# A change to a kernel

A Trainium2 kernel in raw Bass. Each change is traced through the code before it is run; then its result is given, and at the end why.

## The inputs

The reference program's inputs, by name, type and shape:

~~~text
L0_attn_hidden_states: float32 [8, 512, 128]
L0_attn_attention_mask: float32 [4, 128]
L0_attn_rel_embeddings: float32 [64, 128]
L0_attn_Wq: float32 [128, 128]
L0_attn_bq: float32 [128]
L0_attn_Wk: float32 [128, 128]
L0_attn_bk: float32 [128]
L0_attn_Wv: float32 [128, 128]
L0_attn_bv: float32 [128]
L0_attn_Wo: float32 [128, 128]
L0_attn_bo: float32 [128]
L0_attn_ln_scale: float32 [128]
L0_attn_ln_bias: float32 [128]
L0_ffn_weight: float32 [128, 128]
L1_attn_Wz_f: float32 [128, 128]
L1_attn_bz_f: float32 [128]
L1_attn_Wh_f: float32 [128, 128]
L1_attn_bh_f: float32 [128]
L1_attn_Wz_b: float32 [128, 128]
L1_attn_bz_b: float32 [128]
L1_attn_Wh_b: float32 [128, 128]
L1_attn_bh_b: float32 [128]
L1_attn_W_out: float32 [256, 128]
L1_attn_b_out: float32 [128]
L1_ffn_w_router: float32 [128, 8]
L1_ffn_wi: float32 [8, 128, 512]
L1_ffn_wo: float32 [8, 512, 128]
L2_attn_context: float32 [2, 256, 96]
L2_attn_Wq: float32 [128, 1024]
L2_attn_Wk: float32 [96, 1024]
L2_attn_Wv: float32 [96, 1024]
L2_attn_Wout: float32 [1024, 128]
L2_attn_bout: float32 [128]
L2_ffn_W_r: float32 [128, 128]
L2_ffn_W_k: float32 [128, 128]
L2_ffn_W_v: float32 [128, 128]
L2_ffn_mu_r: float32 [128]
L2_ffn_mu_k: float32 [128]
L3_attn_qkv_w: float32 [384, 128]
L3_attn_qkv_b: float32 [384]
L3_attn_kn_g: float32 [8]
L3_attn_kn_b: float32 [8]
L3_attn_vn_g: float32 [8]
L3_attn_vn_b: float32 [8]
L3_attn_temperature: float32 [16, 1, 1]
L3_attn_attn_bias: float32 [16, 8, 8]
L3_attn_p1_w: float32 [128, 128]
L3_attn_p1_b: float32 [128]
L3_attn_p2_w: float32 [128, 128]
L3_attn_p2_b: float32 [128]
L3_ffn_norm_g: float32 [128]
L3_ffn_norm_b: float32 [128]
L3_ffn_slot_g: float32 [128]
L3_ffn_slot_b: float32 [128]
L3_ffn_scale: float32 [1]
L3_ffn_slot_embeds: float32 [16, 64, 128]
L3_ffn_Wg: float32 [16, 128, 256]
L3_ffn_bg: float32 [16, 256]
L3_ffn_Wu: float32 [16, 128, 256]
L3_ffn_bu: float32 [16, 256]
L3_ffn_Wd: float32 [16, 256, 128]
L3_ffn_bd: float32 [16, 128]
~~~

## The kernel

This version passes the check below. Parts that the changes do not touch are left out, as marked.

~~~python
import numpy as np
from contextlib import ExitStack
import concourse.bass as bass
from concourse import mybir
F32 = mybir.dt.float32
F32R = mybir.dt.float32r
BF = mybir.dt.bfloat16
ACT = mybir.ActivationFunctionType
ALU = mybir.AluOpType
AX = mybir.AxisListType
NB, NT, NH = 8, 32, 16
SEQ = 512
NBH = NB * NH
SLOTS = 6
FRAME_D = (0, 576, 256, 832)
ROW_D = 4 * 128 + 64
ROW = ROW_D + FRAME_D[3] + 192
BACK_D = ROW_D - 64
BACK = BACK_D + FRAME_D[3] + 192
QSZ = 2 * 16 * 48 * 512 + 16 * 12 * 512
# ... lines 21 to 33 left out
def constants():
# ... lines 35 to 61 left out
    pat = np.zeros((128, 3), np.float32)
    pat[54:57, 0] = 1
    pat[48:51, 1] = 1
    pat[51:54, 2] = 1
    c["pat"] = pat
    c["mask16"] = (i[:, None] % 16 == i[None, :16]).astype(np.float32)
# ... lines 68 to 72 left out
    def wait_ge(self, sem, value):
        if value > self.seen.get(sem.name, 0):
            self.seen[sem.name] = value
            self.e.wait_ge(sem, value)
# ... lines 77 to 81 left out
class Arena:
    def __init__(self, nc, ar, at):
        self.nc, self.ar, self.at, self.top, self.n = nc, ar, at, 0, 0
# ... lines 85 to 90 left out
    def take(self, *dims, rows=128):
        n = int(np.prod(dims))
        ap = self.ar[0:rows, self.top:self.top + n]
        self.top += -(-n // 8) * 8
        assert self.top <= self.ar.shape[1], self.top
        return self.view(ap, dims)
# ... lines 97 to 99 left out
    def rounded(self, name, *dims):
        n = int(np.prod(dims))
        t = self.nc.alloc_sbuf_tensor_at(name, [128, n], F32R, offset=self.at + 4 * self.top)
# ... lines 103 to 107 left out
def flat(ap):
    return ap.rearrange("p a b -> p (a b)")
def strided(ap, *dims):
    return bass.AP(ap.tensor, ap.offset, [ap.ap[0], *(list(d) for d in dims)])
def quarters(ap):
    return ap.rearrange("p (q c) -> p q c", q=4)
def mm(pe, out, lhsT, rhs, start, stop):
    return pe.e.matmul(out, lhsT, rhs, start=start, stop=stop)
# ... lines 116 to 119 left out
def act(ac, out, in_, func, bias=0.0, scale=1.0, accum=None):
    return ac.e.activation(out, in_, func, bias=bias, scale=scale, accum_out=accum)
def copy(ac, out, in_):
    return ac.e.activation(out, in_, ACT.Copy, bias=0.0, scale=1.0)
# ... lines 124 to 127 left out
def tt(en, out, in0, in1, op):
    return en.e.tensor_tensor(out, in0, in1, op)
# ... lines 130 to 134 left out
    return dv.e.tensor_reduce(out, in_, AX.X, ALU.max, negate=True)
# ... lines 136 to 142 left out
def add_least(dv, out, in0, in1, least):
    return dv.e.tensor_tensor_reduce(out, in0, in1, -1.0, 3.0e38, ALU.add, ALU.min, least)
# ... lines 145 to 160 left out
def program(nc, a, out):
    ctx = ExitStack()
    with ctx:
# ... lines 164 to 176 left out
        AR = sb("AR", [128, 40660])
        XNr = nc.alloc_sbuf_tensor_at("XNr", [128, NT, 128], F32R, offset=xn_at)
        XTr = nc.alloc_sbuf_tensor_at("XTr", [128, NT * 128], F32R, offset=xt_at)
        PS = ctx.enter_context(nc.psum_tensor("PS", [128, 8, 512], F32))
        scr = nc.dram_tensor("scr", [SLOTS, 128 * ROW], F32, kind="Internal").ap()
# ... lines 182 to 187 left out
        n_v, n_q, n_y, n_xd, n_xp, n_tr, n_xt = (sem("n_" + k) for k in ("v", "q", "y", "xd", "xp", "tr", "xt"))
# ... lines 189 to 242 left out
                norm_tr(pe, L, k, n_pool(k // 2), k)
        def tr(pe, out, in_):
            k = in_.shape[0]
            return pe.e.transpose(out, in_, ident[0:k, 0:k])
        A0 = Arena(nc, AR, ar_at)
        PTN = 6
        ptb = A0.take(PTN, 4, 512)
        wq, wk, wv, wo, sw = (A0.take(128) for _ in range(5))
        steps, window, bvt = A0.take(2, 128), A0.take(256), A0.take(128)
        colb, pat, mask16, far, gdif = A0.take(2), A0.take(3), A0.take(16), A0.take(2), A0.take(1)
        relT, oh, bkt = ptb[:, 0, 0, 0:64], ptb[0:64, 0, 1, 0:258], ptb[0:64, 0, 2, 0:128]
        posk, PGF, PGR = ptb[0:64, 1, 0, 0:128], ptb[:, 1, 1, 0:256], ptb[:, 1, 2, 0:256]
        PGS = ptb[:, 1, 3, 0:384].bitcast(BF).rearrange("p (a s) -> p a s", a=3)
        zero = flat(ptb[:, 2, :, :])
        PGO = A0.take16(2, 16, 128)
# ... lines 258 to 270 stand in the diff
        CW_ENDS, CW_MID = (0, 1536), (768, 1216)
        in_xn = 2 * BACK
# ... lines 273 to 279 stand in the diff
        RD = A0.take(4, 4)
        MX = A0.take(8)
        T1 = A0.take(4, 128)
        XR = A0.take(512)
        CTT = flat(T1)
        nst4 = A0.take(4, 6)
        lst, lmv, ly, lv, ltmp, loff = A0.take(4, 6), A0.take(4, 2), A0.take(4), A0.take(4), A0.take(4), A0.take(4)
        minus_half = A0.take(4)
        NT0 = dict(st=flat(PB[0].rearrange("p (a b) -> p a b", b=1))[:, 0:192].rearrange("p (a b) -> p a b", b=6),
                   mv=PB[1][:, 0:64].rearrange("p (a b) -> p a b", b=2),
                   y=PB[2][:, 0:32], v=PB[2][:, 64:96], tmp=PB[2][:, 128:160])
        B_PV, B_G, B_M = 5, 6, 7
        FIRST = {"q": 2, "k": 3, "v": 7, "far": 4, "g0": 6}
        def small_bank(what, b):
            return PS[:, B_M if b else FIRST.get(what, B_M), :]
        def band_bank(n, x):
            return PS[:, 4 if n < 2 and x else B_G, :]
# ... lines 297 to 299 left out
        G_AT.update({4 * n - 16 + 2 * x: (n, x) for n in range(6, NBH) for x in range(2)})
        CORR_AT = {0: (2, 1), 1: (3, 0), 2: (3, 1), 3: (4, 0), 4: (4, 1), 5: (5, 0), 6: (5, 1), 7: (6, 0), 8: (6, 1)}
        CORR_AT.update({4 * n - 18 + 2 * x: (n, x) for n in range(7, NBH) for x in range(2)})
        WRITE_AT = {1: 2, 3: 3, 5: 4}
        WRITE_AT.update({4 * n - 13: n for n in range(5, NBH)})
        READ_AT = {3: 2}
        READ_AT.update({4 * n - 7: n for n in range(3, NBH)})
        TMP0 = (XR, flat(T1), CT[:, :, :, :, :].rearrange("p a b c d -> p (a b c d)"))
# ... lines 308 to 311 left out
        sgn, set_mm, set_dv, set_ac, sel_ok, pg_w, pg_r = (sem("set_" + k) for k in ("sgn", "mm", "dv", "ac", "sel", "pgw", "pgr"))
        s_mm, s_mx, s_ex, t_mm, to_a = (sem("l0_" + k) for k in ("s_mm", "s_mx", "s_ex", "t_mm", "to_a"))
        g_mm, g_o, p_cr, p_w = (sem("l0_" + k) for k in ("g_mm", "g_o", "p_cr", "p_w"))
# ... lines 315 to 321 left out
        wr = [sem(f"l0_wr{k}") for k in range(2)]
        rd = [sem(f"l0_rd{k}") for k in range(3)]
        STEPS0 = 4 * NBH + 28
        AHEAD = {"q": 1, "k": 3, "far": 13, "g0": 22, "v": 51}
        XF_OUT = {2: "q", 4: "k", 14: "far", 23: "g0"}
        SPLIT_AT = 5
        HEADS = (33, 47, 62)
        ENDS = [{"heads": 17, "ct": 19, "mo": 29, "sw": 31, "stats": (34, 36, 38, 40), "var": 42, "root": 42, "scale": 46,
                 "norm": (47, 48, 49, 50), "sum": 51, "last": (58, 58, 60, 60), "lastvar": 62}] * NB
        ENDS += [{"heads": 14, "ct": 16, "mo": 18, "stats": (19, 19, 19, 19), "var": 19, "root": 19, "scale": 20, "norm": (20, 20, 20, 20),
                  "sw": 19, "sum": 21, "last": (22, 22, 22, 22), "lastvar": 22}]
        def small(u):
# ... lines 334 to 337 left out
            if b + 1 < NB:
                uses += [(k, b + 1, 0) for k, at in AHEAD.items() if r == at]
# ... lines 340 to 342 left out
        order = [(k, 0, 0) for k in ("q", "k", "v", "far", "g0")]
        for u in range(STEPS0):
            order += small(u)
        number, emptied, n_ac, n_dv = {}, [], 0, 0
        for i, use in enumerate(order):
            number[use] = i
            if use[0] in ("q", "k", "far", "g0", "ct"):
                n_ac += 1
                emptied.append((m_ac, n_ac))
# ... lines 352 to 357 stand in the diff
            en.wait_ge(opu[G % 2], 32 * (G // 2 + 1))
        def l0_pe(pe):
            pe.wait_ge(ld_pos, 80)
            mm(pe, PS[0:64, 7, 0:128], relT, wk, True, True).then_inc(set_mm, 1)
            pe.wait_ge(set_dv, 1)
            mm(pe, PS[:, 6, 0:256], posk, oh[:, 0:256], True, True)
            mm(pe, PS[:, 6, 256:258], posk, oh[:, 256:258], True, True).then_inc(set_mm, 1)
            def bank(use):
                what, b, _ = use
                i = number[use]
                if i >= 5:
                    pe.wait_ge(*emptied[i - 1])
                return small_bank(what, b)
            def small_mm(use):
                what, b, g = use
                ps = bank(use)
                if what in ("q", "k"):
                    ins = mm(pe, ps, wq if what == "q" else wk, XT[:, b * SEQ:b * SEQ + SEQ], True, True)
                elif what == "far":
                    pe.wait_ge(*emptied[number["q", b, 0]])
# ... lines 378 to 388 stand in the diff
                        ins = mm(pe, ps[:, q * 128:q * 128 + 128], XT[:, i * 128:i * 128 + 128], wv, True, True)
                elif what == "heads":
                    pe.wait_ge(os_c, 4 * b + g + 1)
                    for q in range(4):
                        ins = tr(pe, ps[:, q * 128:q * 128 + 128], OS[:, q * 128:q * 128 + 128])
                elif what == "ct":
                    pe.wait_ge(*emptied[number["heads", b, 3]])
                    for q in range(4):
                        ins = tr(pe, ps[:, q * 128:q * 128 + 128], CT[:, q, :, :, :].rearrange("p g h d -> p (g h d)"))
                elif what == "mo":
                    pe.wait_ge(*emptied[number["ct", b, 0]])
                    for q in range(4):
                        i = b * 4 + q
                        band(ps[:, q * 128:q * 128 + 128], XT[:, i * 128:i * 128 + 128], ident, True)
                        ins = add(ps[:, q * 128:q * 128 + 128], CTT[:, q * 128:q * 128 + 128], wo, True)
                else:
                    pe.wait_ge(sgn, 1)
                    for q in range(4):
                        i = b * 4 + q
                        ins = mm(pe, ps[:, q * 128:q * 128 + 128], XT[:, i * 128:i * 128 + 128], sw, True, True)
                ins.then_inc(m_mm, 1)
            def g_of(n, x):
                G, hh = divmod(n, 4)
                loaded(pe, G)
                if n >= 2:
                    pe.wait_ge(g_o, 2 * n + x)
                elif n:
                    pe.wait_ge(g_o, x + 1)
                for q in range(4):
                    ins = mm(pe, band_bank(n, x)[:, q * 128:q * 128 + 128], OP[G % OPN][x][:, hh, q * 128:q * 128 + 128],
                             PGO[:, x, n % 16, :], True, True)
                ins.then_inc(g_mm, 1)
            def scores(v):
                n, ib = divmod(v, 4)
                G, hh = divmod(n, 4)
                (OQ, OL), OU = OP[G % OPN], OPU[G % 2]
                S = PS[:, v % 3, :]
# ... lines 426 to 432 stand in the diff
                if ib == 0:
                    band(S[:, 128:256], frame(n, 1, -64, 64), ident, False)
                elif ib == 3:
                    band(S[:, 256:384], frame(n, 2, 192, 320), ident, False)
                else:
                    beside = S[:, 128 * ib - 64:128 * ib]
                    band(strided(beside, (192, 2), (1, 64)), frame(n, ib - 1, 192, 320), halves_swapped, False)
                far_step = 128 * ib + 64
                add(S[:, 0:far_step], q, OL[:, hh, 0:far_step], True)
                add(S[:, far_step:512], q, OU[:, hh, far_step:512], True).then_inc(s_mm, 1)
            def frame(n, f, lo, hi):
                at = BACK_D + FRAME_D[f]
                return CD[n % 3][:, at + lo:at + hi]
# ... lines 446 to 449 left out
            def p_tr(v):
                T = PS[:, 3 + v % 2, :]
                pe.wait_ge(s_ex, v + 1)
                if v >= 2:
                    pe.wait_ge(to_a, v - 1)
                for jb in range(4):
                    ins = tr(pe, T[:, jb * 128:jb * 128 + 128], PB[v % PBN][:, jb * 128:jb * 128 + 128])
                ins.then_inc(t_mm, 1)
            def pv(G, jb):
                b, g = divmod(G, 4)
                OB = PS[:, B_PV, :]
                if jb == 0:
                    pe.wait_ge(to_a, 16 * G + 16)
                    pe.wait_ge(*emptied[number["v", b, 0]])
                    if G:
                        pe.wait_ge(os_c, G)
                for hh in range(4):
                    ins = mm(pe, OB[32 * hh:32 * hh + 9, :], VA[b % 2][:, jb, g * 4 + hh, :], ptb[:, (4 * G + hh) % PTN, jb, :],
# ... lines 468 to 472 left out
            for j in range(4):
                ins = tr(pe, PS[:, 0, j * 128:j * 128 + 128], XN[:, j, :])
            ins.then_inc(n_tr, 1)
            pe.wait_ge(ld[0], 9 * 16)
            pe.wait_ge(set_dv, 4)
            pe.wait_ge(n_xt, 1)
# ... lines 479 to 489 stand in the diff
            for n in range(2):
                g_of(n, 0)
                g_of(n, 1)
                for k in (4 + 2 * n, 5 + 2 * n):
                    pe.wait_ge(n_xt, k - 3)
                    norm_tr(pe, 0, k, 4, k % 4)
            pe.wait_ge(n_xt, 8)
            pe.wait_ge(*emptied[number["v", 0, 0]])
            for u in range(STEPS0):
# ... lines 499 to 506 stand in the diff
                    small_mm(use)
                G, r = divmod(u - 21, 16)
                if 0 <= G < 4 * NB and r in (0, 2, 4, 6):
                    pv(G, r // 2)
        def l0_dv(dv):
# ... lines 512 to 522 left out
            def split(k, half):
                P, x, tmp = PARTS[k], XF[:, k, :], TMP0[k]
# ... lines 525 to 530 left out
            dv.e.memset(zero, 0.0).then_inc(dv_init, 1)
# ... lines 532 to 539 left out
            dv.e.tensor_copy(far, PS[:, 6, 256:258]).then_inc(set_dv, 1)
# ... lines 541 to 550 left out
            ts(dv, colb[:, 0:1], colb[:, 0:1], SC, None, ALU.mult).then_inc(set_dv, 1)
# ... lines 552 to 554 left out
            dv.step(dv.e.memset(SELF, 0.0))
            dv.settle()
            for x in range(2):
                for y in range(2):
                    dv.step(ts(dv, SEL[:, x, :, y], mask16, far[:, y:y + 1], None, ALU.mult))
            dv.step(tt(dv, gdif, far[:, 0:1], far[:, 1:2], ALU.subtract))
            dv.settle()
            dv.step(ts(dv, SEL[:, 1], SEL[:, 1], SC, None, ALU.mult))
            dv.step(ts(dv, SELD[:, 0], mask16, gdif, None, ALU.mult))
            dv.settle()
            ts(dv, SELD[:, 1], SELD[:, 0], SC, None, ALU.mult).then_inc(sel_ok, 1)
# ... lines 566 to 577 left out
            def v_out(b):
                dv.wait_ge(m_mm, number["v", b, 0] + 1)
                dv.wait_ge(po_init, VA_0)
                if b >= 2:
                    dv.wait_ge(pv_mm, 4 * (b - 1))
                tt(dv, VA[b % 2][:, :, :, 0:8], small_bank("v", b).rearrange("p (q h d) -> p q h d", q=4, h=16),
                   bc(bvt.rearrange("p (h d) -> p h d", h=16).unsqueeze(1), [128, 4, 16, 8]), ALU.add).then_inc(m_dv, 1)
            def g_out(n, x):
                dv.wait_ge(g_mm, 2 * n + x + 1)
# ... lines 587 to 600 stand in the diff
                ends = CW_ENDS[n % 2]
                at = (ends, CW_MID[0] - 64, CW_MID[1] - 192, ends + 192)[ib]
                dv.wait_ge(s_mm, v + 1)
# ... lines 604 to 610 stand in the diff
                dv.settle()
                dv.step(dv.e.reciprocal(RD, ps[:, :, :, 8]))
                dv.settle()
                if b and g == 0:
                    dv.wait_ge(m_mm, number["ct", b - 1, 0] + 1)
                tt(dv, CT[:, :, g, :, :], ps[:, :, :, 0:8], bc(RD.unsqueeze(3), [128, 4, 4, 8]), ALU.mult).then_inc(m_dv, 1)
            def mo_out(b):
                dv.wait_ge(m_mm, number["mo", b, 0] + 1)
                dv.wait_ge(ld_end, 4 * 16)
                tt(dv, T1, quarters(PS[:, B_M, :]), bc(bot.unsqueeze(1), [128, 4, 128]), ALU.add).then_inc(m_dv, 1)
            def tail(b, r):
                at, xs = ENDS[b + 1], slice(b * 4, b * 4 + 4)
                for q in range(4):
                    if r == at["stats"][q]:
                        dv.wait_ge(*emptied[number["mo", b, 0]])
                        dv.step(dv.e.bn_stats(lst[:, q, :], T1[:, q, :]))
                if r == at["var"]:
# ... lines 628 to 633 left out
                if r == at["scale"]:
# ... lines 635 to 639 left out
                if r == at["sw"] + 1:
                    dv.wait_ge(m_mm, number["sw", b, 0] + 1)
                    tt(dv, X[:, xs, :], quarters(PS[:, B_M, :]), X[:, xs, :], ALU.add).then_inc(m_dv, 1)
                for q in range(4):
                    if r == at["last"][q]:
                        dv.wait_ge(t1_ok, b + 1)
                        dv.step(dv.e.bn_stats(nst4[:, q, :], X[:, 4 * b + q, :]))
                if r == at["lastvar"]:
# ... lines 648 to 658 left out
            for u in range(STEPS0 + 1):
                n, ib = divmod(u, 4)
                b, r = divmod(u, 64)
                if 0 <= u - 1 < 4 * NBH:
# ... lines 663 to 665 left out
                if b >= 1:
                    at = ENDS[b]
                    if r == at["heads"] + 1:
                        heads_out(b - 1, 3)
                    if r == at["mo"] + 1:
# ... lines 671 to 676 left out
        def l0_ac(ac):
            def pattern(tile, x):
                act(ac, flat(tile), zero, ACT.Identity, bias=pat[:, x:x + 1]).then_inc(op_init, 1)
            ac.wait_ge(dv_init, PT_0)
            act(ac, NT0["tmp"][:, 24:32], zero[:, 0:8], ACT.Sqrt)
# ... lines 682 to 691 left out
            def xf_out(what, b):
                ps, k = small_bank(what, b), ("q", "k", "far", "g0").index(what)
                ac.wait_ge(m_mm, number[what, b, 0] + 1)
                ac.wait_ge(sp_p, 6 * b)
                ac.wait_ge(set_dv, 7)
                if what == "g0":
                    if b >= 2:
                        ac.wait_ge(p_cr, 2 * 16 * (b - 1))
                    steps_of = ps.rearrange("p (q x c) -> p x q c", q=4, x=2)
                    copy(ac, G0A[b % 2], steps_of[:, :, :, 32:48]).then_inc(m_ac, 1)
                elif what == "far":
                    copy(ac, XF[:, 2, :], ps).then_inc(m_ac, 1)
                else:
                    act(ac, XF[:, k, :], ps, ACT.Identity, bias=colb[:, k:k + 1], scale=1.0 if k else SC).then_inc(m_ac, 1)
            def split_ac(b, k, half):
                P, x, tmp = PARTS[k], XF[:, k, :], XR
                if half == 0:
                    ac.wait_ge(*emptied[number[("q", "k", "far")[k], b, 0]])
                    if b:
                        ac.wait_ge(qw[(b - 1) % 2], NQW * ((b - 1) // 2 + 1))
                    copy(ac, P[:, 0], x).then_inc(sp_a, 1)
                else:
                    ac.wait_ge(sp_p, 6 * b + 2 * k + 1 if b else SPLIT0[k, 0])
# ... lines 715 to 728 stand in the diff
                if G:
                    ac.wait_ge(m_mm, number["heads", (G - 1) // 4, (G - 1) % 4] + 1)
                copy(ac, OS, PS[:, B_PV, :]).then_inc(os_c, 1)
            def ct_out(b):
                ac.wait_ge(m_mm, number["ct", b, 0] + 1)
                ac.wait_ge(t1_ok, b)
                copy(ac, CTT, PS[:, B_M, :]).then_inc(m_ac, 1)
            xf_out("q", 0)
            split_ac(0, 0, 0)
            xf_out("k", 0)
            split_ac(0, 1, 0)
            norm_root(ac, 0, NT0, 1)
            split_ac(0, 0, 1)
# ... lines 742 to 749 stand in the diff
            norm_xt1(ac, 0, 3, 3)
            pattern(OP[1][1], 1)
            norm_root(ac, 0, NT0, 2)
            pattern(OPU[1], 2)
            norm_xt1(ac, 0, 4, 0)
# ... lines 755 to 758 left out
            norm_xt1(ac, 0, 6, 2)
            norm_xt1(ac, 0, 7, 3)
            act(ac, sw, sw, ACT.Sign).then_inc(sgn, 1)
            for u in range(STEPS0 + 1):
                n, ib = divmod(u, 4)
# ... lines 764 to 771 stand in the diff
                    k, late = divmod(r - SPLIT_AT, 3)
                    if 0 <= k < 6 and late == 0:
                        split_ac(b + 1, k // 2, k % 2)
                G, k = divmod(u - 28, 16)
                if k == 0 and 0 <= G < 4 * NB:
                    os_out(G)
                if b >= 1:
                    if r == ENDS[b]["ct"] + 1:
                        ct_out(b - 1)
                    for q in range(4):
                        if r == ENDS[b]["norm"][q]:
                            ac.wait_ge(tn_v, 2 * b)
                            ins = act(ac, T1[:, q, :], T1[:, q, :], ACT.Identity, bias=loff[:, q:q + 1], scale=ly[:, q:q + 1])
                            if q == 3:
                                ins.then_inc(tn_n, 1)
        def l0_po(po):
            po.e.memset(PGO, 0.0).then_inc(po_init, 1)
            for k in range(2):
                po.e.memset(GG[k], 0.0).then_inc(po_init, 1)
# ... lines 791 to 793 left out
            def split(b, k, half):
                P, x, tmp = PARTS[k], XF[:, k, :], XR
# ... lines 796 to 801 left out
            def corr(n, x):
                b, h = divmod(n, 16)
                step = G0A[b % 2][:, x, :, h:h + 1]
                po.wait_ge(*emptied[number["g0", b, 0]])
                if n >= 1:
                    po.wait_ge(g_o, 2 * (n - 1) + x + 1)
                tt(po, TMP[:, x], bc(steps[:, x].unsqueeze(1), [128, 4, 128]), bc(step, [128, 4, 128]), ALU.mult).then_inc(p_cr, 1)
            def own_ends(n):
                C, at = CD[n % 3], CW_ENDS[n % 2]
                po.wait_ge(rd[n % 3], 16 * (n // 3 + 1))
                po.wait_ge(po_init, CW_0)
                if n >= 2:
                    po.wait_ge(s_mx, 4 * (n - 1))
                tt(po, strided(CW[:, at:at + 192], (512, 2), (1, 192)), strided(C[:, 0:192], (320, 2), (1, 192)),
                   strided(window[:, 64:256], (-64, 2), (1, 192)), ALU.mult).then_inc(p_w, 1)
            def own_middle(n):
                C = CD[n % 3]
                if n >= 1:
                    po.wait_ge(s_mx, 4 * n - 1)
                tt(po, strided(CW[:, CW_MID[0]:CW_MID[0] + 256], (CW_MID[1] - CW_MID[0], 2), (1, 256)),
                   strided(C[:, 64:320], (128, 2), (1, 256)), bc(window.unsqueeze(1), [128, 2, 256]), ALU.mult).then_inc(p_w, 1)
            def tail(b):
# ... lines 824 to 830 left out
                po.wait_ge(*emptied[number["sw", b, 0]])
# ... lines 832 to 834 left out
            po.e.memset(CW, 0.0).then_inc(po_init, 1)
# ... lines 836 to 842 left out
            for u in range(STEPS0 + 1):
                n, ib = divmod(u, 4)
                b, r = divmod(u, 64)
                if ib == 2 and n + 1 < NBH:
                    own_ends(n + 1)
                if ib == 0 and 1 <= n < NBH:
# ... lines 849 to 860 left out
        def l0_sp(sp):
            sp.wait_ge(set_dv, 6)
            sp.wait_ge(set_ac, 2)
            sp.e.dma_start(bass.AP(pgd.tensor, 0, [[128, 128], [128 * 128, 6], [1, 128]]),
                           flat(PGS).rearrange("p (a s) -> p a s", a=6)).then_inc(pg_w, 16)
            sp.wait_ge(pg_w, 16)
            sp.wait_ge(po_init, PGO_0)
            for k in range(2):
                for part, first, step, times in PLACES[1 - k]:
                    for x in range(first, first + step * times, step if step > 1 else times):
                        n = times if step == 1 else 1
                        src = bass.AP(pgd.tensor, (2 * part + k) * 128 * 128, [[0, n], [2048, 8], [1, 2048]])
                        sp.e.dma_start(flat(PGO[8 * x:8 * (x + n), k]), src).then_inc(pg_r, 16)
            def q_write(b, k):
# ... lines 875 to 882 left out
                if k == 2:
                    for x in range(2):
                        dst = bass.AP(qsc.tensor, base + x * 32 * 1536, [[1536, 32], [1, 1536]])
                        sp.e.dma_start(dst, flat(PARTS[2][64 * x:64 * x + 32])).then_inc(qw[b % 2], 16)
                    return
                for part, first, step, times in PLACES[k]:
                    dst = bass.AP(qsc.tensor, base + first * 8 * 8192, [[512, 128], [step * 8 * 8192, times], [1, 512]])
                    sp.e.dma_start(dst, bc(PARTS[k][:, part:part + 1, :], [128, times, 512])).then_inc(qw[b % 2], 16)
            def rows(G, k):
                return bass.AP(qsc.tensor, G // 4 % 2 * QSZ + k * 16 * 48 * 512 + G % 4 * 2048, [[8192, 48], [1, 2048]])
            def far_rows(G, k, n):
                at = G // 4 % 2 * QSZ + 2 * 16 * 48 * 512 + (32 * (k // 2) + 8 * (G % 4) + k % 2) * 1536
                return bass.AP(qsc.tensor, at, [[512, n], [3072, 4], [1, 512]])
            def load_group(G):
                o, done = OP[G % OPN], opl[G % OPN]
# ... lines 898 to 901 left out
                sp.e.dma_start(flat(o[0][0:48]), rows(G, 0)).then_inc(done, 16)
                sp.e.dma_start(o[0][48:54], far_rows(G, 0, 6)).then_inc(done, 16)
                sp.e.dma_start(flat(o[1][0:48]), rows(G, 1)).then_inc(done, 16)
                sp.e.dma_start(o[1][54:57], far_rows(G, 2, 3)).then_inc(done, 16)
            def load_upper(G):
                sp.wait_ge(qw[G // 4 % 2], NQW * (G // 8 + 1))
                sp.wait_ge(op_init, (3, 6)[min(G, 1)])
                if G >= 2:
                    sp.wait_ge(s_mm, 16 * (G - 1))
                sp.e.dma_start(flat(OPU[G % 2][0:48]), rows(G, 1)).then_inc(opu[G % 2], 16)
                sp.e.dma_start(OPU[G % 2][54:57], far_rows(G, 3, 3)).then_inc(opu[G % 2], 16)
            def write(n):
# ... lines 914 to 922 stand in the diff
                    sp.wait_ge(s_mm, 4 * (n - 2))
                    sp.wait_ge(p_w, 2 * (n - 2))
                src = bass.AP(scr.tensor, n % SLOTS * 128 * ROW + 64, [[ROW - 1, 128], [1, BACK]])
                sp.e.dma_start(CD[n % 3], src).then_inc(rd[n % 3], 16)
            for k in range(3):
# ... lines 928 to 937 left out
            for u in range(4 * NBH):
# ... lines 939 to 942 left out
                if u % 16 == 2 and u // 16 + 1 < NBH // 4:
                    load_upper(u // 16 + 1)
                if u % 16 == 6 and u // 16 + 2 < NBH // 4:
# ... lines 946 to 952 left out
        def after_l0(en):
            en.wait_ge(s_mm, 4 * NBH)
# ... lines 955 to 960 left out
            en.wait_ge(p_cr, 2 * NBH)
            en.wait_ge(p_w, 2 * NBH)
        A1 = Arena(nc, AR, ar_at)
        names1 = ["wz_f", "wh_f", "wz_b", "wh_b"]
        w1 = [A1.take(128) for _ in names1]
# ... lines 966 to 972 left out
        L, L2, E1, E2, W_ = (A1.take(NT, 8) for _ in range(5))
        m8, s8 = A1.take(NT), A1.take(NT)
        A_, (Z0, *ZG) = [A1.take(512) for _ in range(3)], [A1.take(512) for _ in range(6)]
        Z_, G_ = [Z0, *ZG[:2]], ZG[2:]
        zg_at = A1.top - 5 * 512
        H_ = [A1.take(512) for _ in range(4)]
        XIN = A1.take(8, 8, 64)
        EO1 = A1.take(4, 8, 128)
        HT = [A1.take(4, 512) for _ in range(2)]
        HT += [quarters(AR[0:128, zg_at:zg_at + 2048])]
        DD = [A1.take(8, 64) for _ in range(5)]
# ... lines 984 to 987 left out
        LESS, DIST = m8, flat(E1).rearrange("p (k c) -> p k c", k=4)
# ... lines 989 to 992 left out
        rt_mm, rt_dv, rt_ac = (sem("l1_rt_" + k) for k in ("mm", "dv", "ac"))
# ... lines 994 to 1004 left out
        def l1_pe(pe):
# ... lines 1006 to 1008 left out
            def unit(u):
# ... lines 1010 to 1013 left out
                mm(pe, PS[:, 2 * u % 4, :], w1[2 * d], xb, True, True).then_inc(u_mm, 1)
                if u >= 2:
                    pe.wait_ge(g_dv, u - 1)
                mm(pe, PS[:, (2 * u + 1) % 4, :], w1[2 * d + 1], xb, True, True).then_inc(u_mm, 1)
            def scan_out(b):
# ... lines 1019 to 1022 left out
                for q in range(4):
                    sl = slice(q * 128, q * 128 + 128)
                    mm(pe, ps[:, sl], H_[2 * b % 4][:, sl], wout[:, 0, :], True, False)
                    ins = mm(pe, ps[:, sl], H_[(2 * b + 1) % 4][:, sl], wout[:, 1, :], False, True)
                ins.then_inc(so_mm, 1)
            for i in range(NT):
                ins = mm(pe, PS[:, 6, i * 8:i * 8 + 8], XT[:, i * 128:i * 128 + 128], router, True, True)
            ins.then_inc(rt_mm, 1)
            v1, v2 = (E.rearrange("p (b q) e -> p b q e", q=4) for E in (E1, E2))
            for b in range(NB):
                unit(2 * b)
                unit(2 * b + 1)
                if b == 3:
                    pe.wait_ge(rt_dv, 2)
                    pe.wait_ge(on_po, 1)
                    for k, v in enumerate((v1, v2)):
                        ov = PS[:, 7, 256 * k:256 * k + 256].rearrange("p (b q e) -> p b q e", q=4, e=8)
                        for q in range(4):
                            prev = [(v, j) for j in range(q)] + ([(v1, j) for j in range(4)] if k else [])
                            ins = mm(pe, ov[:, :, q, :], trile, v[:, :, q, :], True, not prev)
                            for x, (pv_, j) in enumerate(prev):
                                ins = mm(pe, ov[:, :, q, :], ones128, pv_[:, :, j, :], False, x == len(prev) - 1)
# ... lines 1045 to 1050 left out
            for g in range(8):
# ... lines 1052 to 1054 left out
                for q in range(4):
# ... lines 1056 to 1059 left out
                    mm(pe, ps, XH1[:, i, :], Df, q == 0, False)
                    pe.wait_ge(xl_po, i + 1)
                    mm(pe, ps, XL1[:, i, :], Df, False, q == 3).then_inc(di_mm, 1)
            def down(p):
# ... lines 1064 to 1067 left out
                for g, f, y in [(g, f, y) for g in range(8) for f in range(4) for y in range(2)]:
                    e = 2 * p + y
                    ins = mm(pe, pv_[64 * y:64 * y + 64, g, :], HT[e % 3][:, f, g * 64:g * 64 + 64], wo2[:, e, f, :], f == 0, f == 3)
# ... lines 1071 to 1074 left out
            for e in range(8):
                for f in range(4):
                    if e:
                        pe.wait_ge(ge_ac, 4 * e + f - 3)
                    mm(pe, PS[:, f, :], wi[:, e, f * 128:f * 128 + 128], XIN[:, e, :, :].rearrange("p g c -> p (g c)"),
# ... lines 1080 to 1085 left out
            for u in range(NT + 5):
                i = u - 4
                if 0 <= i < NT and i % 2:
# ... lines 1089 to 1091 left out
                    for c in range(4):
                        for x in (i - 1, i):
                            ins = mm(pe, PS[:, 4 + x % 4, 0:128], CTB[x % 6][:, c, :], EO1[:, c, x // 4, :], c == 0, c == 3)
# ... lines 1095 to 1097 left out
                if 0 <= i < NT:
# ... lines 1099 to 1104 left out
                    for c in range(4):
                        ins = tr(pe, PS[:, i % 2, c * 128:c * 128 + 128], Df[:, c * 128:c * 128 + 128])
# ... lines 1107 to 1210 left out
        def l1_ac(ac):
# ... lines 1212 to 1217 left out
            for u in range(16):
# ... lines 1219 to 1224 left out
                act(ac, A_[u % 3], p0, ACT.Sigmoid, bias=c1x[:, 2 * d:2 * d + 1], scale=-1.0).then_inc(a_ac, 1)
                act(ac, Z_[u % 3], p0, ACT.Sigmoid, bias=c1[:, 2 * d:2 * d + 1]).then_inc(a_ac, 1)
                ac.wait_ge(u_mm, 2 * u + 2)
                act(ac, G_[u % 3], p1, ACT.Sigmoid, bias=c1[:, 2 * d + 1:2 * d + 2]).then_inc(a_ac, 1)
                if u == 1:
                    ac.wait_ge(rt_dv, 1)
                    act(ac, PROB, PROB, ACT.Exp).then_inc(rt_ac, 1)
# ... lines 1232 to 1250 left out
            ac.step(act(ac, LESS, PROB[:, :, BY_AC[0]], ACT.Copy, scale=-1.0))
            ac.settle()
            for u in range(NT + 2):
                if u < NT:
                    if u >= 5:
                        ac.wait_ge(ct_mm, u - 4)
                    for e in BY_AC:
                        dist = DIST[:, u % 2, :]
                        ac.step(act(ac, dist, iota, ACT.Abs, bias=PRI[:, u, e:e + 1], scale=-1.0))
                        ac.settle()
                        ins = act(ac, DD[u % 5][:, e, :], dist, ACT.Relu, bias=PROB[:, u, e:e + 1], scale=LESS[:, u:u + 1])
# ... lines 1262 to 1310 left out
        GU = [A2.take(1024, rows=96) for _ in range(2)]
# ... lines 1312 to 1314 left out
        PB2 = [A2.take(512) for _ in range(4)]
        XR2, XK2, KA, RG, OT2 = (A2.take(512) for _ in range(5))
# ... lines 1317 to 1320 left out
        v3, q3, y3, off3, up3, yy3 = (A2.take(4) for _ in range(6))
# ... lines 1322 to 1329 left out
        s2_mm, s2_mx, s2_ex, s2_rc, nd_dv, nd_po, t2_mm, hi2_ac, lo2_dv, pv2_mm, oc2_ac = (
            sem("l2_" + k) for k in ("s_mm", "s_mx", "s_ex", "s_rc", "nd_dv", "nd_po", "t_mm", "hi", "lo", "pv", "oc"))
# ... lines 1332 to 1366 left out
        def l2_pe(pe, l3_step):
            pe.wait_ge(ld_w2, 80)
            for k in range(4):
                w, u = ((wkT, wqT), (wvT, wout2))[k // 2]
                for x in range(4):
                    h = 4 * (k % 2) + x
                    ins = mm(pe, PS[0:96, k, x * 128:x * 128 + 128], w[:, h, :], u[:, h, :], True, True)
# ... lines 1374 to 1376 left out
            for k in range(16):
# ... lines 1378 to 1381 left out
                if k % 2 == 0:
                    ins = mm(pe, PS[:, k % 8, :], GU[0][:, h * 128:h * 128 + 128], ctxT, True, True)
                else:
                    ins = mm(pe, PS[:, k % 8, :], ctxT[:, j * 128:j * 128 + 128], GU[1][:, g * 512:g * 512 + 512], True, True)
# ... lines 1386 to 1400 left out
            def p_tr(v):
                T = PS[:, 3 + v % 2, :]
                pe.wait_ge(*normed(v))
                if v >= 2:
                    pe.wait_ge(lo2_dv, v - 1)
                for jb in range(4):
                    ins = tr(pe, T[:, jb * 128:jb * 128 + 128], PB2[v % 4][:, jb * 128:jb * 128 + 128])
                ins.then_inc(t2_mm, 1)
# ... lines 1409 to 1420 left out
            def misc(what, b):
# ... lines 1422 to 1426 left out
                if what == "k":
                    pe.wait_ge(fx_dv, 2 * b + 1)
                    ins = mm(pe, ps, w3[:, 1, :], XK2, True, True)
                if what == "r":
                    pe.wait_ge(fx_dv, 2 * b + 2)
                for q in range(4):
                    sl = slice(q * 128, q * 128 + 128)
                    if what == "r":
                        ins = mm(pe, ps[:, sl], XR2[:, sl], w3[:, 0, :], True, True)
                    elif what == "v":
                        pe.wait_ge(fk_po, b + 1)
                        ins = mm(pe, ps[:, sl], KA[:, sl], w3[:, 2, :], True, True)
                    elif what == "ot":
                        pe.wait_ge(oc2_ac, b + 1)
                        ins = tr(pe, ps[:, sl], OT2[:, sl])
                    elif what == "xt":
                        pe.wait_ge(n_xd, V3 + 2 * b + 1)
                        ins = tr(pe, ps[:, sl], XN[:, 4 * b + q, :])
                ins.then_inc(mi_mm, 1)
            for u in range(STEPS2):
                if u == 4:
                    pe.wait_ge(n_xt, 24)
                if 0 <= u - 5 < NV2:
                    p_tr(u - 5)
# ... lines 1451 to 1459 left out
        def l2_dv(dv, l3_step):
# ... lines 1461 to 1546 left out
            for u in range(STEPS2):
# ... lines 1548 to 1555 left out
                for b in range(NB):
# ... lines 1557 to 1566 left out
                    stat, var, _, scale, _, scale2 = norm3(b)
# ... lines 1568 to 1580 left out
                    if t == scale[0]:
                        scales(b)
                    if t == scale[1]:
# ... lines 1584 to 1588 left out
        def l2_ac(ac, l3_step):
            for k in range(4):
                ac.wait_ge(gu_mm, k + 1)
                act(ac, GU[k // 2][:, (k % 2) * 512:(k % 2) * 512 + 512], PS[0:96, k, :], ACT.Copy,
                    scale=1.0 if k // 2 else C2).then_inc(gu_ac, 1)
# ... lines 1594 to 1615 left out
            def shifted(b, i):
# ... lines 1617 to 1620 left out
                act(ac, dst[:, 1:], XTb[:, b, 0:SEQ - 1], ACT.Copy, scale=mu1[:, k:k + 1]).then_inc(fx_ac, 1)
# ... lines 1622 to 1627 left out
            def exp(v):
# ... lines 1629 to 1632 left out
                act(ac, PB2[v % 4], PS[:, v % 3, :], ACT.Exp, bias=MX2[:, m:m + 1], accum=DN2[:, m:m + 1]).then_inc(s2_ex, 1)
            def tokens(b, r):
                first, _, copied, sums, second = at3(b)
                for q in range(4):
                    xt, nt = X[:, 4 * b + q, :], XN[:, 4 * b + q, :]
                    off, y = off3[:, q:q + 1], y3[:, q:q + 1]
                    if r == first[q]:
                        ac.wait_ge(s2_mm, 32 * b + 32)
                        ac.wait_ge(n_y, V3 + 2 * b + 1)
                        ins = act(ac, nt, xt, ACT.Identity, bias=off, scale=y)
                        if q == 3:
                            ins.then_inc(n_xd, 1)
                    if r == sums[q]:
                        act(ac, xt, xt, ACT.Identity, bias=off, scale=up3[:, q:q + 1])
                    if r == second[q]:
                        ac.wait_ge(n_y, V3 + 2 * b + 2)
                        ac.wait_ge(n_xd, V3 + 2 * b + 1)
                        ins = act(ac, nt, nt, ACT.Copy, scale=yy3[:, q:q + 1])
# ... lines 1651 to 1656 left out
            for u in range(STEPS2):
# ... lines 1658 to 1664 left out
                for b in range(NB):
                    if u - 32 * b == 7:
                        ac.wait_ge(mi_mm, use2["r", b])
                        ac.wait_ge(fo_po, 2 * b)
                        act(ac, RG, PS[:, 7, :], ACT.Tanh, scale=0.5).then_inc(fr_ac, 1)
# ... lines 1670 to 1679 left out
        def l2_po(po, l3_step):
# ... lines 1681 to 1689 left out
            for u in range(STEPS2):
                for b in range(NB):
                    if u - 32 * b == 0:
                        if b:
                            po.wait_ge(mi_mm, use2["r", b - 1])
                        for _, dst in MIXED:
# ... lines 1696 to 1733 left out
        KV = [A3.take(4, 256) for _ in range(2)]
        QT = [A3.take(512) for _ in range(3)]
        SM = [A3.take(3, 128) for _ in range(2)]
        KM = A3.take(128)
        assert A3.top <= mh_at + 8192
        PB3 = [A3.take(512) for _ in range(4)]
# ... lines 1740 to 1796 left out
        s3_mm, s3_mx, s3_ex, s3_rc, nd3_dv, nd3_ac, t3_mm, hi3_ac, lo3_dv, pv3_mm, so3_ac = (
            sem("l3_" + k) for k in ("s_mm", "s_mx", "s_ex", "s_rc", "nd_dv", "nd_ac", "t_mm", "hi", "lo", "pv", "slots"))
# ... lines 1799 to 1802 left out
        c_mj, c_ot, c_dn, c_tr, c_x = (sem("l3_c_" + k) for k in ("mj", "ot", "dn", "tr", "x"))
# ... lines 1804 to 1815 left out
        def in_order(pieces, inputs):
            at = {u: [(pieces[u - 8 * b], b) for b in range(NB) if u - 8 * b in pieces] + ([(inputs[u], 0)] if u in inputs else [])
# ... lines 1818 to 1824 left out
        def f_empty(en, use):
# ... lines 1826 to 1828 left out
            else:
                en.wait_ge(f_dv, cnt_dv[{"kv0": "kv0", "kv1": "kv1", "km": "km", "kq": "ta", "p2": "x2", "tr": "z",
# ... lines 1831 to 1839 left out
        def l3_pe(pe):
# ... lines 1841 to 1893 left out
            def p_tr(v):
                T = PS[:, T_BANK[v % 2], :]
                if v % 4 == 1:
                    pe.wait_ge(nd_po, NPO3 + v // 4 + 1)
                elif v % 4 == 3:
                    pe.wait_ge(nd3_ac, v // 4 + 1)
                else:
                    pe.wait_ge(nd3_dv, v // 2 + 1)
                if v < 2:
                    pe.wait_ge(lo2_dv, NV2)
                if v >= 2:
                    pe.wait_ge(lo3_dv, v - 1)
                for jb in range(4):
                    ins = tr(pe, T[:, jb * 128:jb * 128 + 128], PB3[v % 4][:, jb * 128:jb * 128 + 128])
                ins.then_inc(t3_mm, 1)
# ... lines 1909 to 2054 left out
        def l3_ac(ac):
            def front(what, b):
# ... lines 2057 to 2079 left out
                elif what == "hi":
                    ac.wait_ge(f_pe, cnt_pe["tr", b])
# ... lines 2082 to 2107 left out
            def exp(v):
# ... lines 2109 to 2114 left out
                act(ac, PB3[v % 4], PS[:, S_BANK[v % 3], :], ACT.Exp, bias=MX3[:, m:m + 1], accum=DN3[:, m:m + 1]).then_inc(s3_ex, 1)
            def step(u):
# ... lines 2117 to 2124 left out
                if 0 <= v - 4 < NV3 and v % 4 == 3:
                    m = (v - 4) % 8
                    ac.wait_ge(s3_rc, v - 3)
                    act(ac, PB3[(v - 4) % 4], PB3[(v - 4) % 4], ACT.Copy, scale=DN3[:, m:m + 1]).then_inc(nd3_ac, 1)
# ... lines 2129 to 2132 left out
                if j == 0 and 0 <= g < 2 * NB:
                    ac.wait_ge(pv3_mm, g + 1)
                    act(ac, SLT[:, 8 * (g % 2):8 * (g % 2) + 8, g // 2, :], PS[:, 7, :].rearrange("p (e s) -> p e s", e=8),
                        ACT.Identity, bias=ncol[:, 1:2], scale=ncol[:, 0:1]).then_inc(so3_ac, 1)
            return step
        def l3_po(po):
            def front(what, b):
# ... lines 2140 to 2153 left out
                elif what == "polo":
                    po.wait_ge(f_ac, cnt_ac["xnh", b])
                    po.wait_ge(f_pe, cnt_pe["tr", b])
# ... lines 2157 to 2243 left out
        def ex_dv(dv):
# ... lines 2245 to 2249 left out
            for e in range(16):
                for f in range(2):
                    dv.wait_ge(up3_mm, 4 * e + 2 * f + 2)
                    dv.wait_ge(ge3_ac, 2 * e + f + 1)
                    G = GB[e % 3][:, f, :]
# ... lines 2255 to 2268 left out
        def ex_ac(ac):
# ... lines 2270 to 2272 left out
            for e in range(16):
                if e < 15:
                    prep_ac(ac, e + 1)
                for f in range(2):
# ... lines 2277 to 2279 left out
                    act(ac, GB[e % 3][:, f, :], PS[:, 2 * f, :], ACT.Gelu, bias=fb[:, e, 0, f:f + 1]).then_inc(ge3_ac, 1)
# ... lines 2281 to 2304 left out
        def co_pe(pe):
# ... lines 2306 to 2314 left out
            def p_tr(v):
                T = PS[:, 4 + v % 2, :]
                pe.wait_ge(s3_ex, NV3 + v + 1)
                if v >= 2:
                    pe.wait_ge(lo3_dv, NV3 + v - 1)
                else:
                    pe.wait_ge(eo3_dv, 7)
                for jb in range(4):
                    ins = tr(pe, T[:, jb * 128:jb * 128 + 128], PBC[v % 3][:, jb * 128:jb * 128 + 128])
                ins.then_inc(t3_mm, 1)
# ... lines 2325 to 2398 left out
        def co_ac(ac):
            def exp(v):
# ... lines 2401 to 2404 left out
                act(ac, PBC[v % 3], PS[:, v % 4, :], ACT.Exp, bias=MJ[:, i % 4:i % 4 + 1], accum=DNC[:, i, x:x + 1]).then_inc(s3_ex, 1)
# ... lines 2406 to 2573 left out
~~~

## The check

Each version is built for the chip and then run in the instruction-level simulator with its race detector on. The run must end, and the outputs must be finite and agree with the reference within bounds. A version can fail by a data race, a semaphore race, a deadlock, NaN or inf, wrong values, a read of memory that it has not written, or a refusal by the build. The simulator fills memory that was never written with NaN and refuses most reads of bytes that still belong to an earlier tile. The race detector takes semaphore waits and drains, with what follows from them, as order. Queue order serves between TensorE's matmuls and transposes, except in the row-tile case below; on another engine it does not order a compute instruction's write after an earlier compute instruction's read, whatever the distance. It also counts as data races, when nothing orders them, two engines on one PSUM bank and 32-partition quadrant, reads included; two matmuls from different row tiles of one tiling mode into one bank and quadrant; and two Pool instructions in which different Q7 cores both read or both write the same 16 partitions, the cores being counted from each operand's start partition. A wait on an engine's compute instruction covers its earlier compute instructions. Most reads of SBUF or PSUM bytes last written under another tensor's name are refused, padding included.

## Change 1, to the kernel above

~~~diff
--- before.py
+++ after.py
@@ -258,13 +258,12 @@
         OPN = 3
         OP = [[A0.take16(4, 512) for _ in range(2)] for _ in range(OPN)]
         OPU = [A0.take16(4, 512) for _ in range(2)]
-        SELF = A0.take(2, 64)
+        SELF = A0.take(2, 48)
         SEL, SELD = SELF[:, :, 0:32].rearrange("p x (h y) -> p x h y", y=2), SELF[:, :, 32:48]
         XF = A0.take(3, 512)
         PARTS = [A0.take16(3, 512) for _ in range(3)]
         VA = [A0.take(4, 16, 9) for _ in range(2)]
-        GG = [A0.take(ROW) for _ in range(2)]
-        GD = lambda k: strided(GG[k][:, ROW_D:ROW_D + 128], (576, 2), (256, 2), (1, 128))
+        GG = [A0.take(1024) for _ in range(2)]
         XNf = XN[:, :, :].rearrange("p a b -> p (a b)")
         CD = [A0.take(BACK), XNf[:, 0:BACK], XNf[:, BACK:2 * BACK]]
         CW = A0.take(2240)
@@ -273,7 +272,7 @@
         G0A = [A0.take(2, 4, 16), XNf[:, in_xn:in_xn + 128].rearrange("p (x q h) -> p x q h", x=2, q=4)]
         OS = XNf[:, in_xn + 128:in_xn + 640]
         lnsc, lnb, bot = (XNf[:, in_xn + 640 + 128 * k:in_xn + 768 + 128 * k] for k in range(3))
-        PBN = 3
+        PBN = 6
         PB = [A0.take(512) for _ in range(PBN)]
         TMP = A0.take(2, 4, 128)
         CT = A0.take(4, 4, 4, 8)
@@ -352,6 +351,8 @@
             else:
                 n_dv += 1
                 emptied.append((m_dv, n_dv))
+        def written(n):
+            return 96 * min(n // 2 + 1, SLOTS // 2) + 48 * max(0, n // 2 + 1 - SLOTS // 2)
         def loaded(en, G):
             en.wait_ge(opl[G % OPN], 64 * (G // OPN + 1))
         def loaded_u(en, G):
@@ -378,11 +379,16 @@
                     pe.wait_ge(*emptied[number["k", b, 0]])
                     pe.wait_ge(sel_ok, 1)
                     for x in range(2):
-                        ins = mm(pe, ps[64 * x:64 * x + 64, :], SELF[:, x], XF[:, x, :], True, True)
+                        ins = mm(pe, ps[64 * x:64 * x + 48, :], SELF[:, x], XF[:, x, :], True, True)
                 elif what == "g0":
-                    pe.wait_ge(*emptied[number["far", b, 0]])
+                    pe.wait_ge(*emptied[number["k" if b == 0 else "far", b, 0]])
                     for q in range(4):
-                        ins = tr(pe, ps[:, q * 128:q * 128 + 128], XF[:, 2, q * 128:q * 128 + 128])
+                        if b:
+                            ins = tr(pe, ps[:, q * 128:q * 128 + 128], XF[:, 2, q * 128:q * 128 + 128])
+                            continue
+                        for x in range(2):
+                            ins = mm(pe, ps[:, q * 128 + 64 * x + 32:q * 128 + 64 * x + 48], XF[:, x, q * 128:q * 128 + 128], SELD[:, x],
+                                     True, True)
                 elif what == "v":
                     for q in range(4):
                         i = b * 4 + q
@@ -426,7 +432,7 @@
                 loaded(pe, G)
                 loaded_u(pe, G)
                 if v >= 3:
-                    pe.wait_ge(s_ex, v - 2)
+                    pe.wait_ge(s_mx, v - 2)
                 pe.wait_ge(rd[n % 3], 16 * (n // 3 + 1))
                 q = OQ[:, hh, ib * 128:ib * 128 + 128]
                 band(S[:, 128 * ib:128 * ib + 128], frame(n, ib, 64, 192), ident, True)
@@ -479,11 +485,10 @@
             small_mm(("q", 0, 0))
             small_mm(("k", 0, 0))
             norm_tr(pe, 0, 1, 4, 1)
-            for what in ("v", "far"):
+            for what in ("v", "far", "g0"):
                 small_mm((what, 0, 0))
             norm_tr(pe, 0, 2, 4, 2)
             norm_tr(pe, 0, 3, 4, 3)
-            small_mm(("g0", 0, 0))
             pe.wait_ge(*emptied[number["g0", 0, 0]])
             pe.wait_ge(pg_r, 8 * 16)
             pe.wait_ge(dv_init, PV_0)
@@ -499,8 +504,8 @@
                 n, ib = divmod(u, 4)
                 if n < NBH:
                     scores(u)
-                if 0 <= u - 4 < 4 * NBH:
-                    p_tr(u - 4)
+                if 0 <= u - 5 < 4 * NBH:
+                    p_tr(u - 5)
                 if u in G_AT:
                     g_of(*G_AT[u])
                 for use in small(u):
@@ -587,14 +592,8 @@
                 dv.wait_ge(p_cr, 2 * n + x + 1)
                 dv.wait_ge(po_init, GG_0)
                 if n >= 2:
-                    dv.wait_ge(wr[n % 2], 16 * (n // 2))
-                step = TMP[:, x]
-                if x == 0:
-                    ins = tt(dv, GG[n % 2][:, 0:512], band_bank(n, x), flat(step), ALU.add)
-                else:
-                    by_block = band_bank(n, x).rearrange("p (h o c) -> p o h c", h=2, o=2)
-                    ins = tt(dv, GD(n % 2), by_block, step.rearrange("p (h o) c -> p o h c", h=2), ALU.add)
-                ins.then_inc(g_o, 1)
+                    dv.wait_ge(wr[n % 2], written(n - 2))
+                tt(dv, GG[n % 2][:, 512 * x:512 * x + 512], band_bank(n, x), flat(TMP[:, x]), ALU.add).then_inc(g_o, 1)
             def least(v):
                 n, ib = divmod(v, 4)
                 S = PS[:, v % 3, :]
@@ -604,7 +603,9 @@
                 dv.wait_ge(p_w, 2 * n + (2 if ib in (1, 2) else 1))
                 if v >= 8:
                     dv.wait_ge(s_ex, v - 7)
-                add_least(dv, S, S, CW[:, at:at + 512], MX[:, v % 8:v % 8 + 1]).then_inc(s_mx, 1)
+                if v >= PBN:
+                    dv.wait_ge(t_mm, v - PBN + 1)
+                add_least(dv, PB[v % PBN], S, CW[:, at:at + 512], MX[:, v % 8:v % 8 + 1]).then_inc(s_mx, 1)
             def heads_out(b, g):
                 ps = PS[:, B_M, :].rearrange("p (q h r) -> p q h r", q=4, h=4)
                 dv.wait_ge(m_mm, number["heads", b, g] + 1)
@@ -715,14 +716,15 @@
                     copy(ac, P[:, 1], tmp if b else TMP0[k]).then_inc(sp_a, 1)
             def exp(v):
                 ac.wait_ge(s_mx, v + 1)
-                if v >= PBN:
-                    ac.wait_ge(t_mm, v - PBN + 1)
-                act(ac, PB[v % PBN], PS[:, v % 3, :], ACT.Exp, bias=MX[:, v % 8:v % 8 + 1], scale=-1.0).then_inc(s_ex, 1)
+                act(ac, PB[v % PBN], PB[v % PBN], ACT.Exp, bias=MX[:, v % 8:v % 8 + 1], scale=-1.0).then_inc(s_ex, 1)
             def p_out(v):
                 n, ib = divmod(v, 4)
                 ac.wait_ge(t_mm, v + 1)
                 if n >= PTN:
                     ac.wait_ge(pv_mm, (n - PTN) // 4 + 1)
+                elif n == 2:
+                    for k in range(2):
+                        ac.wait_ge(wr[k], written(SLOTS - 2 + k))
                 copy(ac, ptb[:, n % PTN, :, ib * 128:ib * 128 + 128], quarters(PS[:, 3 + v % 2, :])).then_inc(to_a, 1)
             def os_out(G):
                 ac.wait_ge(pv_mm, G + 1)
@@ -742,8 +744,8 @@
             split_ac(0, 1, 1)
             xf_out("far", 0)
             split_ac(0, 2, 0)
+            xf_out("g0", 0)
             split_ac(0, 2, 1)
-            xf_out("g0", 0)
             norm_xt1(ac, 0, 1, 1)
             pattern(OP[1][0], 0)
             norm_xt1(ac, 0, 2, 2)
@@ -764,8 +766,8 @@
                 b, r = divmod(u, 64)
                 if 0 <= u - 2 < 4 * NBH:
                     exp(u - 2)
-                if 0 <= u - 5 < 4 * NBH:
-                    p_out(u - 5)
+                if 0 <= u - 6 < 4 * NBH:
+                    p_out(u - 6)
                 if b + 1 < NB:
                     if r in XF_OUT:
                         xf_out(XF_OUT[r], b + 1)
@@ -914,9 +916,17 @@
                 sp.wait_ge(g_o, 2 * n + 2)
                 if n >= SLOTS:
                     sp.wait_ge(rd[(n - SLOTS) % 3], 16 * ((n - SLOTS) // 3 + 1))
-                sp.e.dma_start(bass.AP(scr.tensor, n % SLOTS * 128 * ROW, [[ROW, 128], [1, ROW]]), GG[n % 2]).then_inc(wr[n % 2], 16)
+                at, W, done = n % SLOTS * 128 * ROW, GG[n % 2], wr[n % 2]
+                if n < SLOTS:
+                    for first, step, times, width in ((512, 1024, 2, 64), (704, 576, 2, 128), (960, 0, 1, 192)):
+                        sp.e.dma_start(bass.AP(scr.tensor, at + first, [[ROW, 128], [step, times], [1, width]]),
+                                       zero[:, 0:times * width].rearrange("p (a b) -> p a b", a=times)).then_inc(done, 16)
+                sp.e.dma_start(bass.AP(scr.tensor, at, [[ROW, 128], [1, 512]]), W[:, 0:512]).then_inc(done, 16)
+                for o in range(2):
+                    frames = strided(W[:, 512 + 128 * o:640 + 128 * o], (256, 2), (1, 128))
+                    sp.e.dma_start(bass.AP(scr.tensor, at + ROW_D + 576 * o, [[ROW, 128], [256, 2], [1, 128]]), frames).then_inc(done, 16)
             def read(n):
-                sp.wait_ge(wr[n % 2], 16 * (n // 2 + 1))
+                sp.wait_ge(wr[n % 2], written(n))
                 if n % 3:
                     sp.wait_ge(n_tr, 8)
                 if n >= 3:
~~~

### Trace

1. Hunks in order.
- `SELF` goes from 64 to 48 columns per x; `GG` from `take(ROW)` (1600) to `take(1024)`; `GD` is removed.
- `PBN` goes from 3 to 6.
- `written(n)` is new and counts increments of `wr[n%2]`.
- "far" writes `ps[64 * x:64 * x + 48, :]`; "g0" for b=0 becomes direct matmuls of XF and SELD.
- `scores` waits `s_mx` instead of `s_ex`.
- Setup order on TensorE: "g0" now follows "far" directly.
- `p_tr` is one step later.
- `g_out` writes 512 contiguous columns per x.
- `least` writes PB instead of PSUM and waits `t_mm`.
- `exp` works in place in PB; `p_out` for n==2 waits on `wr`, and runs one step later.
- `xf_out("g0", 0)` moves before `split_ac(0, 2, 1)`.
- `write` becomes three data DMAs, plus three zero DMAs for n<6; `read` waits `written(n)`.

2. Space, in floats.
- ptb 12288, five weights 640, steps/window/bvt 640, small ones 48: 13616.
- PGO 2048, OP 6144, OPU 2048: 23856.
- SELF 96, XF 1536, PARTS 2304, VA 1152: 28944.
- GG 2048, CD 1536, CW 2240, G0A 128: 34896.
- PB 3072, TMP 1024, CT 512, RD 16, MX 8: 39528.
- T1 512, XR 512, nst4 24, lst 24, five rounded `take(4...)` of 8 each plus minus_half 8: 40648.

The limit is 40660, so 48 bytes per partition remain. With SELF at 64 the total would be 40680, which explains the narrowing. It fits.

3. Do the DMA pieces tile a scr row? ROW = 576+832+192 = 1600. Data covers 0..512, then 576..704, 832..960, 1152..1280 and 1408..1536. Zeros cover 512..576 and 1536..1600 (step 1024), 704..832 and 1280..1408 (step 576), 960..1152. All 1600 are covered without overlap. The source column 512+128o+256h goes to ROW_D+576o+256h, the same map as the removed `by_block`. From n=6 on the slot keeps its zeros, since n%6 reuses it.

4. Semaphore counts. n=0: 6 DMAs, 96, and `written(0)`=96. n=4: 288. n=6: 288+48=336, matching three DMAs. `g_out(n)` waits `written(n-2)` before filling GG, and SP waits `g_o`, so write n starts only when the earlier ones on that semaphore are complete. Each wait is for the full total, as the Trainium skill's DMA page requires (only the full increment means that the data has landed).

5. Is `zero` (ptb slot 2) alive for write 5? `p_out` with n==2 overwrites it first at v=8, ACT step 14, and waits `wr[k]` for `written(4)` and `written(5)`, 288 each. Could that deadlock? write(5) is at SP step 7 and needs g_o 12. `CORR_AT` puts (5,1) at step 6; the small-n `G_AT` entries are left out. Up to TensorE step 8, `p_tr` reaches 3 and needs to_a 2, from ACT step 7. Nothing there needs p_out(8), so the line `elif n == 2:` closes the overwrite without a visible cycle. DVE's memset of `zero` precedes any g_o, which orders the first DMA read.

6. Score pipeline.
- scores(3) reuses bank 0 after s_mx 1; least(0) was its only reader, since exp no longer reads PSUM.
- least(6) writes PB[0] after t_mm 1, from p_tr(0) at TensorE step 5, itself after s_ex 1.
- Middle, v=100: PB[4] waits t_mm 95, which is p_tr(94); MX[4] waits s_ex 93.
- Progress: p_tr(v) at step v+5 needs p_out(v-2) at ACT step v+4, behind exp(v+2); that needs scores(v+2) and p_tr(v-4), both issued earlier.
- Last: p_tr(511) at 516 and p_out(511) at 517, below 540.

The new operand is legal: one PSUM input, SBUF output, all at partition 0.

7. NT0 lives in PB[0..2], which DVE now overwrites. least(0) waits s_mm 1; TensorE had waited `n_xt` 8 before the loop, after ACT's norm_root calls and the normalisation that feeds `norm_tr`. That chain orders those scratch readers as far as the printed lines show.

8. g0 for b=0. Output [128 tokens, 16] at q*128+64x+32 is exactly what `steps_of[:, :, :, 32:48]` reads. It waits for k's emptying, which covers q on the same ACT queue; `sel_ok` was waited for in "far" just before. The increment orders stay m_mm q,k,v,far,g0 and m_ac q,k,far,g0. XF[:,0] is overwritten only after `m_mm` for ("q",1). This closes.

9. "far" with 48 columns: are all rows that are read also written? The writes go to partitions 0..47 and 64..111. The reader is unchanged: `copy(ac, XF[:, 2, :], ps)`, all 128 partitions and 512 columns. Before the change SELF was 64 wide and memset to 0, so the matmuls also put zeros in rows 48..63 and 112..127. Now nothing in "far" writes those 32 rows.

10. What do those rows hold? For b≥1 the bank is B_M=7, which v(0) wrote whole, so they are stale but finite. For b=0, `FIRST` gives bank 4. Did anything write bank 4 earlier? Setup uses PS[0:64,7], PS[:,6] and PS[:,0]. q is in bank 2, k in 3, v in 7. `norm_tr(pe, 0, 1, 4, 1)`: is bank 4 the target? In the loop over n, `g_of(n, 1)` fills bank 4 for DVE and `norm_tr(pe, 0, k, 4, k % 4)` follows with no g_o wait between, so the bank must be the last argument, 0..3. p_tr(1) and g_of(0,1), the other users of bank 4, come later.

11. Could a memset cover it? `pe.wait_ge(dv_init, PV_0)` suggests that the bank 5 padding (nine rows written per 32, all 128 read by os_out) is cleared on purpose; it is waited for only after "far" and "g0". Some DVE setup lines are left out, so a clear of bank 4 cannot be excluded, but the earlier version had no need of one and no hunk adds one. The Trainium skill's PSUM page states that a matmul leaves data on the inactive partitions of a written quadrant untouched, so M=48 does not fill rows 48..63.

12. Consequence: the first `xf_out("far", 0)` reads 32 never-written partitions of bank 4 and copies them into XF[:,2]; the splits carry them into PARTS[2]. `q_write` sends only rows 64x..64x+32, and g0 for b=0 no longer transposes XF[:,2], so the outputs themselves may stay clean. The read itself is still of unwritten memory, filled with NaN.

13. Weighing: space, the DMA tiling, semaphore totals and the PB ring close. The one open fault is the unwritten part of bank 4 at block 0, met on every schedule, early in setup. The forecast is a failure by reading unwritten memory; NaN on the way is the neighbouring reading, and an unseen clear of bank 4 would let it pass.

Verdict before the run: it reads memory that it has not written, or goes out of bounds (chance of passing: 30 in 100).

### Result

The version read memory that it had not written, or went out of bounds.

~~~text
RuntimeError: Attempt to read data for psum tensor PS (id: 1) accessed memory that's partially uninitialized
~~~

## Trying a fix

Steps 9 and 10 found it: "psum tensor PS" is bank 4 in block 0, and "partially uninitialized" fits partitions 48 to 63 and 112 to 127, which `xf_out("far", 0)` copies. A zero matmul fills them first; `SELF` at 64 columns exceeds the arena by 20 floats.

~~~diff
--- before.py
+++ after.py
@@ -379,4 +379,6 @@
                     pe.wait_ge(*emptied[number["k", b, 0]])
                     pe.wait_ge(sel_ok, 1)
+                    if b == 0:
+                        mm(pe, ps, zero[:, 0:128], zero[:, 0:512], True, True)
                     for x in range(2):
                         ins = mm(pe, ps[64 * x:64 * x + 48, :], SELF[:, x], XF[:, x, :], True, True)
~~~

The zero matmul writes all 128 partitions and 512 columns of bank 4 before the two far matmuls. `sel_ok` orders it after the memset of `zero`, and `p_out(8)` overwrites that slot only after later TensorE work. No count or space changes. Later blocks read finite stale rows in bank 7. The remaining risk is a second fault that this early stop hid, in the g0 order, the `PB` ring or the scratch DMAs. Chance of passing: 77 in 100.

The patched version passed the check.

The run confirms that bank 4 was the place: with all of it written before `xf_out("far", 0)`, nothing else in the version is refused; it was not run on a chip. The patch adds no wait. As far as the printed lines show, it only quiets the check: the rows that it fills are copied into `XF[:, 2]` and split, but they reach no output. It costs one more matmul in block 0 and keeps the narrow `SELF`. Later blocks still copy stale rows of bank 7, which `v` had written whole; no other printed place needs mending.

## Why change 1 failed

The rule is that an evacuation copy may read only rows that some instruction has written, and a matmul writes only as many rows as its stationary operand has columns. Before the change `SELF` was 64 wide and zeroed, so its columns 48..63 put zeros in the rows that the copy takes beyond the 48 useful ones.

On a chip (not run) the bank holds whatever earlier kernels left. Printed lines send only rows 0..31 and 64..95 through `q_write`, and block 0's g0 no longer reads `XF[:, 2]`, so only the checker objects, as far as printed.

The trace in hindsight. The forecast of the failure was right. Steps 9 to 12 decided it, and they hold.

Step 10 rested partly on a guess: `norm_tr` is left out, and its bank was inferred from a missing `g_o` wait. Step 11 left open a clear of bank 4 in unseen DVE lines; the message and the repair settle that none covered these rows. Step 12 said only that the outputs may stay clean, which no run of the unrepaired version shows. The arena total of 40648, the row tiling, the `written` counts, the six-deep `PB` ring and the new g0 matmuls stand unchanged in the patched version, so those doubts close in the simulator.

To carry over. When a matmul's output slice is narrowed to save space, compare the rows it now writes with the rows its unchanged evacuation copy reads, at the first use of that PSUM bank, where no earlier write fills the gap.
